# A change to a kernel

A Trainium2 kernel in raw Bass. Each change is traced through the code before it is run; then its result is given, and at the end why.

## The inputs

From the reference program:

~~~python
kernel_name = 'mk_conv_seq_d4_conv_nchw64_r4_4caf64'
~~~

The reference program's inputs, by name, type and shape:

~~~text
x: float32 [8, 16, 64, 64]
L0_conv_gn_w: float32 [16]
L0_conv_gn_b: float32 [16]
L0_conv_gate_w: float32 [16, 16]
L0_conv_gate_b: float32 [16]
L0_conv_upd_w: float32 [16, 16]
L0_conv_upd_b: float32 [16]
L1_conv_w1: float32 [96, 16]
L1_conv_g1: float32 [96]
L1_conv_b1: float32 [96]
L1_conv_m1: float32 [96]
L1_conv_v1: float32 [96]
L1_conv_wd: float32 [96, 1, 3, 3]
L1_conv_g2: float32 [96]
L1_conv_b2: float32 [96]
L1_conv_m2: float32 [96]
L1_conv_v2: float32 [96]
L1_conv_we: float32 [8, 16, 96]
L1_conv_g3: float32 [16]
L1_conv_b3: float32 [16]
L1_conv_m3: float32 [16]
L1_conv_v3: float32 [16]
L1_conv_wr: float32 [8, 16]
L1_conv_br: float32 [8]
L2_conv_w1: float32 [16, 16, 3, 3]
L2_conv_b1: float32 [16]
L2_conv_ow1: float32 [18, 16, 3, 3]
L2_conv_ob1: float32 [18]
L2_conv_g1: float32 [16]
L2_conv_be1: float32 [16]
L2_conv_w2: float32 [16, 16, 3, 3]
L2_conv_b2: float32 [16]
L2_conv_ow2: float32 [18, 16, 3, 3]
L2_conv_ob2: float32 [18]
L2_conv_g2: float32 [16]
L2_conv_be2: float32 [16]
L3_conv_centers1: float32 [16, 144]
L3_conv_gamma1: float32 [16]
L3_conv_beta1: float32 [16]
L3_conv_centers2: float32 [16, 144]
L3_conv_gamma2: float32 [16]
L3_conv_beta2: float32 [16]
~~~

## The kernel

This version passes the check below. Parts that the changes do not touch are left out, as marked.

~~~python
from contextlib import ExitStack
import numpy as np
import concourse.bass as bass
from concourse import mybir
F32 = mybir.dt.float32
I32 = mybir.dt.int32
BF16 = mybir.dt.bfloat16
ALU = mybir.AluOpType
ACT = mybir.ActivationFunctionType
AX = mybir.AxisListType
P = 128
B, C, H, W = 8, 16, 64, 64
N = H * W
CH = 512
NCH = N // CH
PIECE = N // 4
CR = CH // W
HID, NT = 96, B * 96 // P
Q = 32
NG3 = HID // Q
NGRP = B * NG3
E = 8
K = 9
PW = W + 2
PADN = PW * PW
XW = W + 4
XN = XW * XW
BLK = 16
BR = H // BLK
BPX = BR * W
QW = 16
NBK = 6
X0 = [0, 11, 22, 33, 44, 54]
WB = [11, 11, 10]
NU = len(WB)
HALO = 3
XQ = W + 2 * HALO
SLOTS = 4
NB = H // SLOTS
KR = K * SLOTS
ER = KR + 3
TW = 22
SX = W // 2
NM = NB // 2
GR = 2 * SLOTS
MROWS = GR + 2
KP = 16
ZROWS = 12
NCHUNK = NB // 2
CHUNKS = [(8 * c + 1 if c else 0, min(8 * c + 9, H)) for c in range(NCHUNK)]
CHUNK_ROWS = 9
XLIM, YLIM, XMID = 1.5, 1.0, 0.5
EPS = 1e-5
D2_EPS = 1e-12
REACH = 67
SPAN = REACH + 1
NG = 5
VEC = {}
# ... lines 59 to 65 left out
NVEC = sum(w for _, w in VEC.values())
WREP = {}
# ... lines 68 to 71 left out
NWREP = sum(w for _, w in WREP.values())
TENSOR_HALVES = ((0, 0), (0, 1), (1, 0), (2, 0), (2, 1), (3, 0), (4, 0), (5, 0), (4, 1))
VECTOR_HALVES = ((1, 1), (3, 1), (5, 1))
BLOCKS = (((1, 0), (1, 1)), ((2, 0), (2, 1)), ((3, 0),), ((3, 1),), ((4, 0),), ((4, 1), (5, 0)), ((5, 1),), (), ())
ROUTE_STEP = 2
FIRST_TAP, SECOND_TAP = 3, 6
CONST = {}
# ... lines 79 to 81 left out
    CONST[name] = (sum(w for _, w in CONST.values()), width)
NCONST = sum(w for _, w in CONST.values())
# ... lines 84 to 86 left out
    def put(name, value):
        o, w = CONST[name]
        c[:, o:o + w] = value
# ... lines 90 to 99 left out
    first = np.array(X0)[np.searchsorted(X0, x, side="right") - 1]
    tap = p % KP
    kx = np.where(tap < K, tap % 3 - 1, 0)
    ramp = (x - first)[None, :] + kx[:, None] + HALO - XMID
# ... lines 104 to 112 left out
def build(nc, x, const, entries, vectors, weights, offset_weights, hidden_weights, out):
    with ExitStack() as ctx:
        SIZE = 53200
        arena = ctx.enter_context(nc.sbuf_tensor("arena", [P, SIZE], F32))
        taken = [0]
        def place(width, at=None):
            if at is None:
                at = taken[0]
                taken[0] += width
            assert at + width <= SIZE, (at, width)
            return at
        def ap(at, dims, p0=0, pn=P):
            return bass.AP(arena, at + p0 * SIZE, [[SIZE, pn]] + [list(d) for d in dims])
        def cols(at, n, p0=0, pn=P):
            return ap(at, [[1, n]], p0, pn)
        CON = place(NCONST)
        VE = place(NVEC)
        WR = place(NWREP)
        def con(name, i=0, n=None):
            o, w = CONST[name]
            return cols(CON + o + i, w if n is None else n)
        def vec(name, i=0, n=1, pn=P):
            o, _ = VEC[name]
            return cols(VE + o + i, n, 0, pn)
        SMALL = place(800)
        small_at = [SMALL]
        def small(n):
            small_at[0] += n
            assert small_at[0] <= SMALL + 800
            return small_at[0] - n
        MATS = place(2 * P + NT * P + NGRP * Q + NT * K * Q)
        W_GATE, W_UPD, W_HID = MATS, MATS + P, MATS + 2 * P
        W_OUT = W_HID + NT * P
        W_WIDE = place(4 * Q)
        W_DIAG = W_OUT + NGRP * Q
        W_XS, W_WR = W_GATE, W_UPD
        W_GATE_X, W_UPD_X = W_DIAG, W_DIAG + P
        W_CONV = [MATS, W_DIAG]
        W_S64 = [W_OUT, W_DIAG + 2 * K * Q]
        assert 2 * K * Q <= (2 + NT) * P and K * 64 <= NGRP * Q and 2 * K * Q + K * 64 <= NT * K * Q
        BIG = taken[0]
        T_HID = [place(N) for _ in range(NT)]
        T_PAD = [place(PADN) for _ in range(4)]
        XIN = place(N)
        INS = ER * W
        GS = ER * TW
        RING = 3
        IN = BIG
        INK = 2 * KR * W
        IN_AT = (IN, IN + 2 * INS, IN + 2 * INS + INK)
        assert (NB - 1) % 3 == 0
        G = IN_AT[2] + INK
        YA = G + RING * 3 * GS
        XA = YA + N
        assert T_PAD[0] <= XA and XA + XN <= T_PAD[3]
        SAMP = XA + XN
        SPAR = 2 * GR * K * SX
        SR = GR * K * SX
        SE = SAMP + 2 * SPAR
        ZB = SE + 2 * 3 * SX
        ZROW = NBK * 64
        ZC = ZB + ZROWS * ZROW
        ZCB = CHUNK_ROWS * C
        ZCS = NBK * ZCB
        place(0, ZC + 2 * ZCS)
        XT = SAMP
        RAW = YA
        D1 = SAMP + SPAR
        NATS = 4 * CH
        assert 8 * CH <= SPAR and 2 * NATS <= min(N, SPAR)
        PROJ = T_PAD[3] + PADN - 2 * CH
        xt_d = nc.dram_tensor("columns", [2, XQ, 4, H, C], F32, kind="Internal").ap()
        off_d = nc.dram_tensor("offsets", [2, B * KP, H, W], F32, kind="Internal").ap()
        batch_d = nc.dram_tensor("offsets_by_batch", [B, NB, 2 * INS], F32, kind="Internal").ap()
        flag_d = nc.dram_tensor("reach", [P, 8], F32, kind="Internal").ap()
        psum = ctx.enter_context(nc.psum_tensor("psum", [P, 8, CH], F32))
        def ps(bank, off, n, pn=P):
            return psum[0:pn, bank, off:off + n]
        def ps_q(quadrant, bank):
            return psum[quadrant * Q:(quadrant + 1) * Q, bank, 0:CH]
        def ps_t(half, bank, off, n):
            return psum[half * 64:(half + 1) * 64, bank, off:off + n]
        def ap_ps(bank, dims, off=0):
            return bass.AP(psum, bank * CH + off, [[8 * CH, P]] + [list(d) for d in dims])
        def sem(name):
            return ctx.enter_context(nc.semaphore(name))
# ... lines 199 to 219 left out
        s_relu = sem("hidden_chunks_written")
        s_clip = sem("hidden_halves_clipped")
        s_dw, s_dwa = sem("depthwise_products_ready"), sem("depthwise_relu_written")
        s_diag = sem("diagonals_ready")
        s_hid = sem("depthwise_halves_clipped")
        s_proj, s_projn = sem("projection_ready"), sem("projection_normed")
        s_xa = sem("layer_result_in_padded_image")
        s_zp = sem("zero_columns_stored")
        s_wc, s_ws = sem("convolution_weights_loaded"), sem("sample_weights_loaded")
        s_ob = sem("offset_bias_ready")
        s_tp = sem("columns_turned")
        s_xta, s_xtv = sem("columns_copied_by_scalar"), sem("columns_copied_by_vector")
        s_xs = [sem("first_columns_stored"), sem("other_columns_stored")]
        s_zc = [sem("even_windows_loaded"), sem("odd_windows_loaded")]
        s_zv, s_za = sem("window_rows_spread_by_vector"), sem("window_rows_spread_by_scalar")
        s_cv, s_cve = sem("offset_products_ready"), sem("offsets_written")
        s_d1 = sem("offsets_bounded")
        s_ds = [sem(f"bounded_offsets_stored_{m}") for m in range(4)]
        s_in = [sem(f"offsets_loaded_{i}_of_three") for i in range(3)]
        s_ar = [sem(f"offsets_arranged_{i}_of_four") for i in range(4)]
        s_u, s_nd, s_g = sem("offset_distances_ready"), sem("y_terms_ready"), sem("tent_products_ready")
        s_un, s_se = sem("samples_ready"), sem("samples_copied")
# ... lines 242 to 254 left out
        def conv_bank(m):
            return 4 if m % 2 == 0 else 0
        HALF = N // 2
        HALF_ROWS = H // 2 + 2
        def dw_bank(step):
            return 0 if (len(TENSOR_HALVES) - 1 - step) % 2 == 0 else 4
        def blocks_before(step):
            return 2 + sum(len(blocks) for blocks in BLOCKS[:step])
        XR = T_HID[4]
        WIDE = [(t, pair, half) for t, half in VECTOR_HALVES for pair in range(4)
                if any(n // (2 * NG3) == pair for n in range(4 * t, 4 * t + 4))]
        assert len(WIDE) == 4
        def spread_pair(pair, half):
            return XR + (2 * pair + half) * CH
        STAT, MV, GV, NC_ = small(6 * NCH), small(4), small(4), small(4)
        ROUT, ROUTL = small(B * E), small(B * E)
        BN = small(3 * NT)
        B2Q = small(2 * NG3)
        GB, GBN, UB = small(1), small(1), small(1)
        NBV = 2 * NT + 1 + NG3
        BV = small(NBV)
        BT2 = small(NT)
        S3, B3 = small(1), small(1)
        WDS = small(NT * K)
        XS = small(1)
        FM = small(4 * 4 * 8)
        FMAX = small(8)
        OB = small(2)
        OBQ = small(4)
        COUNT = small(1)
        ENTRY = small(6)
        LAST = small(1)
        C2 = small(2)
        T0, T1, T2, T3, T4, T5 = T_HID
        FSEL, FW = IN_AT[2], IN_AT[2] + P
        FO = FW + P
        FN = FO + 2 * BPX
        FTY, FTX, FROW, FACC = (FN + (2 + i) * BPX for i in range(4))
        FSUM = G
        FCONV = FSUM + 2 * K
        assert FACC + BPX <= G and FCONV + 2 * K * P <= YA
        FALL = IN_AT[1]
        FKEY = FALL + P * 8
        FHIT = FKEY + K * BLK
        FATTR = FHIT + K * BLK
        FREACH = FATTR + 6 * K * BLK
        FNUMBER = FREACH + 2 * K * BLK
        FTAP = FNUMBER + K * BLK
        assert FNUMBER + 5 * K * BLK <= IN_AT[2]
        REGION = 2 * CR
        RP = REGION + 2
        PAIRN = RP * PW
# ... lines 307 to 312 left out
        W_DT = [place(K * P, SAMP), place(K * P, SAMP + K * P)]
        JUNK = SAMP + 2 * K * P
        def xa_rows(ch):
            return ap(XA + (ch * CR + 2) * XW + 2, [[XW, CR], [1, W]])
        def pad_rows(buf, row, col):
            return ap(buf + row * PW + col, [[PW, CR], [1, W]])
        def loaded(eng, at, low, high):
            return eng.value_load(cols(at, 1, 0, 1).bitcast(I32), min_val=low, max_val=high)
        def in_rows(n):
            return ER if n in (0, NB - 1) else KR
        def in_at(n, axis):
            return IN_AT[n % 3] + axis * in_rows(n) * W
        def in_count(L, n):
            return 64 * ((NB + 2 - n % 3) // 3 * L + n // 3 + 1)
        def arranged(L, n):
            return 32 * ((14 if n % 4 in (0, 3) else 12) * L + 3 * (n // 4 + 1) + (2 if n % 4 == 0 or n == NB - 1 else 0))
        def g_at(unit, d):
            return G + (unit % RING * 3 + d) * GS
        def z_at(row, blk):
            return ZB + (row - 1) % ZROWS * ZROW + blk * 64
        def fresh_rows(n):
            return (0 if n == 0 else SLOTS * n + 1), min(SLOTS * n + SLOTS + 1, H)
        def window_rows(n):
            first, end = fresh_rows(n)
            c = next(c for c, (a, b) in enumerate(CHUNKS) if a <= first < b)
            return c, ((0, 1), (1, end)) if n == 0 else ((first, end),)
        def spread_views(c, a, b, i):
            return (ap(z_at(a, 0) + i * C, [[64, NBK], [ZROW, b - a], [1, C]]),
                    ap(ZC + c % 2 * ZCS + (a - CHUNKS[c][0]) * C, [[ZCB, NBK], [C, b - a], [1, C]]))
        def spread_part(eng, c, a, b, i):
            return eng.tensor_scalar(*spread_views(c, a, b, i), con("image4", i, 1), None, ALU.mult)
        def row_parts(bank, s, rho, y, rows):
            return ((ap(YA + y * W + WB[0] * s, [[W, rows], [TW, 2], [1, WB[0]]]),
                     ap_ps(bank, [[SX, rows], [WB[0], 2], [1, WB[0]]], rho * SX)),
                    (ap(YA + y * W + 2 * TW + WB[2] * s, [[W, rows], [1, WB[2]]]),
                     ap_ps(bank, [[SX, rows], [1, WB[2]]], rho * SX + 2 * WB[0])))
        UNITS = NB * NU
        @block.sync
        def _(sp):
            for i in range(4):
                sp.dma_start(cols(XIN + i * PIECE, PIECE),
                             x.rearrange("b c h w -> (b c) (h w)")[:, i * PIECE:(i + 1) * PIECE]
                             ).then_inc(s_x[i], 16)
            sp.dma_start(cols(CON, NCONST), const).then_inc(s_const, 16)
            sp.dma_start(cols(VE, NVEC), vectors).then_inc(s_vec, 16)
            sp.dma_start(cols(WR, NWREP), weights).then_inc(s_wrep, 16)
            sp.dma_start(cols(W_HID, NT * P), hidden_weights).then_inc(s_hw, 16)
            sp.wait_ge(s_padz, 1)
            for first in (0, W + HALO):
                for r in range(2):
                    sp.dma_start(bass.AP(xt_d.tensor, (r * XQ + first) * 4 * H * C, [[H * C, 4 * HALO], [1, H * C]]),
                                 cols(T_PAD[3], H * C, 0, 4 * HALO)).then_inc(s_zp, 16)
            for pair in (0, 2):
                for ch in range(NCH):
                    sp.wait_ge(s_xsum, ch + 1)
                    sp.dma_start(cols(spread_pair(pair, ch // 4), CH, Q * (ch % 4), Q),
                                 cols(XIN + ch * CH, CH, Q * pair, Q)
                                 ).then_inc(s_xr0[ch // 4] if pair == 0 else s_xr2, 16)
            def store_offsets(L, m):
                sp.wait_ge(s_d1, 4 * L + m + 1)
                for axis in range(2):
                    for h in range(2):
                        sp.dma_start(bass.AP(off_d.tensor, axis * B * KP * N + (2 * m + h) * CH,
                                             [[N, 2 * KP], [2 * KP * N, 4], [1, CH]]),
                                     ap(D1 + m % 2 * NATS, [[CH, 4], [1, CH]], 64 * axis + Q * h, Q)
                                     ).then_inc(s_ds[m], 16)
            def arrange_batch(L, n):
                sp.wait_ge(s_ds[min(SLOTS * n + SLOTS, H - 1) // BLK], 64 * (L + 1))
                if n >= 4:
                    sp.wait_ge(s_u, NB * L + n - 3)
                elif L == 1:
                    sp.wait_ge(s_u, NB)
                def taps(ky, at, step, row, rows):
                    for axis in range(2):
                        sp.dma_start(bass.AP(batch_d.tensor, (2 * n * ER + axis * in_rows(n)) * W + at,
                                             [[2 * NB * INS, B], [step, 3], [1, rows * W]]),
                                     bass.AP(off_d.tensor, (axis * B * KP + 3 * (ky + 1)) * N + row * W,
                                             [[KP * N, B], [N, 3], [1, rows * W]])).then_inc(s_ar[n % 4], 16)
                for ky in (-1, 0, 1):
                    row = SLOTS * n - ky
                    first, end = max(row, 0), min(row + SLOTS, H)
                    at = 3 * (ky + 1) * SLOTS * W
                    taps(ky, at + (first - row) * W, SLOTS * W, first, end - first)
                    if first > row:
                        taps(ky, at, SLOTS * W, first, 1)
                    if end < row + SLOTS:
                        taps(ky, at + (end - row) * W, SLOTS * W, end - 1, 1)
                if n == 0:
                    taps(-1, KR * W, W, 0, 1)
                if n == NB - 1:
                    taps(1, KR * W, W, H - 1, 1)
            sp.wait_ge(s_c1, NCH * NT)
            sp.dma_start(cols(W_CONV[0], 2 * K * Q), offset_weights[0, :, 0:2 * K * Q]).then_inc(s_wc, 16)
            sp.wait_ge(s_proj, NCH)
            sp.dma_start(cols(W_S64[0], K * 64), offset_weights[0, :, 2 * K * Q:]).then_inc(s_ws, 16)
            for L in range(2):
                store_offsets(L, 0)
                arrange_batch(L, 0)
                arrange_batch(L, 1)
                arrange_batch(L, 2)
                store_offsets(L, 1)
                store_offsets(L, 2)
                arrange_batch(L, 3)
                store_offsets(L, 3)
                arrange_batch(L, 4)
                sp.wait_ge(s_am, L + 1)
                sp.dma_start(flag_d, cols(FMAX, 8)).then_inc(s_fd, 16)
                for n in range(4, NB):
                    if n + 1 < NB:
                        arrange_batch(L, n + 1)
                sp.wait_ge(s_fd, 16 * (L + 1))
                sp.wait_ge(s_g, UNITS * L + NU * (NB - 2))
                sp.dma_start(cols(FALL, P * 8, 0, 1),
                             flag_d.rearrange("p k -> (p k)").unsqueeze(0)).then_inc(s_fb, 16)
                sp.dma_start(cols(FNUMBER, 5 * K * BLK, 0, 1),
                             entries.rearrange("k q -> (k q)").unsqueeze(0)).then_inc(s_fb, 16)
                if L == 0:
                    sp.dma_start(cols(W_CONV[1], 2 * K * Q + K * 64), offset_weights[1]).then_inc(s_wc, 16)
            for ch in range(NCH):
                sp.wait_ge(s_res, ch + 1)
                sp.dma_start(out.rearrange("b c h w -> (b c) (h w)")[:, ch * CH:(ch + 1) * CH],
                             cols(OUT3 + ch * CH, CH)).then_inc(s_out, 16)
            sp.wait_ge(s_out, 16 * NCH)
        @block.vector
        def _(dve):
            v = nc.vector
            count = [0]
            def link(ins):
                count[0] += 1
                ins.then_inc(s_v, 1)
                dve.wait_ge(s_v, count[0])
            def chunk_stats(src, ch):
                return v.bn_stats(cols(STAT + 6 * ch, 6), cols(src + ch * CH, CH))
            def channel_stats(shift=None):
                link(v.bn_aggr(cols(MV, 2), cols(STAT, 6 * NCH)))
                if shift is not None:
                    link(v.tensor_tensor(cols(MV, 1), cols(MV, 1), shift, ALU.add))
                v.scalar_tensor_tensor(cols(MV + 1, 1), cols(MV, 1), cols(MV, 1), cols(MV + 1, 1), ALU.mult,
                                       ALU.add).then_inc(s_stat, 1)
# ... lines 452 to 477 left out
            def by_image(at, name, width):
                o, _ = CONST["same_image"]
                return v.tensor_tensor(ap(at, [[width, B], [1, width]]),
                                       ap(WR + WREP[name][0], [[0, B], [1, width]]),
                                       ap(CON + o, [[C, B], [0, width]]), ALU.mult)
# ... lines 483 to 533 left out
            link(v.memset(cols(OBQ, 4), 0.0))
            for axis in range(2):
                ins = v.tensor_scalar(cols(OBQ + 2 * axis, 2, 64 * axis, 64), cols(OB, 2, 64 * axis, 64), 0.25, None,
                                      ALU.mult)
            ins.then_inc(s_ob, 1)
            for t in range(NT):
                v.tensor_tensor(ap(W_DIAG + t * K * Q, [[Q, K], [1, Q]]),
                                ap(CON + CONST["ident_q"][0], [[0, K], [1, Q]]),
                                ap(WDS + t * K, [[1, K], [0, Q]]), ALU.mult).then_inc(s_diag, 1)
            def clip_hidden(t, half):
                first, end = (0, HALF_ROWS) if half == 0 else (HALF_ROWS, PW)
                dve.wait_ge(s_relu, NCH * t + (5 if half == 0 else NCH))
                part = cols(T_PAD[t % 4] + first * PW, (end - first) * PW)
                v.tensor_scalar(part, part, 6.0, None, ALU.min).then_inc(s_clip, 1)
            def clip_depthwise(step):
                t, half = TENSOR_HALVES[step]
                dve.wait_ge(s_dwa, 4 * step + 4)
                part = cols(T_HID[t] + half * HALF, HALF)
                v.tensor_scalar(part, part, 6.0, None, ALU.min).then_inc(s_hid, 1)
            def depthwise(t, half, first, end):
                if first == 0:
                    dve.wait_ge(s_clip, 2 * t + 2)
# ... lines 556 to 563 left out
                if end == K:
                    v.tensor_scalar(acc, acc, 0.0, 6.0, ALU.max, ALU.min).then_inc(s_dvd, 1)
            def pool_channels():
                dve.wait_ge(s_xsum, NCH)
                link(v.tensor_reduce(cols(XS, 1), cols(XIN, N), AX.X, ALU.add))
                v.tensor_tensor(ap(W_WR, [[E, B], [1, E]]), ap(WR + WREP["wr"][0], [[0, B], [1, E]]),
                                ap(CON + CONST["same_image"][0], [[C, B], [0, E]]), ALU.mult)
                v.tensor_copy(cols(W_XS, P), ap(XS, [[0, P]])).then_inc(s_pool_w, 1)
            def bias_route():
                dve.wait_ge(s_route, 1)
                v.scalar_tensor_tensor(ap(ROUTL, [[E, B], [1, E]]),
                                       ap_ps(dw_bank(ROUTE_STEP + 1), [[E, B], [1, E]]), 1.0 / N,
                                       ap(VE + VEC["br"][0], [[0, B], [1, E]]), ALU.mult, ALU.add).then_inc(s_rl, 1)
# ... lines 577 to 639 left out
                                ap(XIN + ch * CH, [[W, CR], [1, W]]), ALU.add).then_inc(s_xa, 1)
            def copy_columns(L, g_):
                dve.wait_ge(s_tp, 8 * L + g_ + 1)
                v.tensor_copy(ap(XT + 4 * g_ * C, [[C, 4], [H // 2 * C, B], [1, C]]),
                              ap_ps(g_, [[P, 4], [C, B], [1, C]])).then_inc(s_xtv, 1)
            def bound_offsets(L, m):
                dve.wait_ge(s_cve, 16 * L + 4 * m + 4)
                if m >= 2:
                    dve.wait_ge(s_ds[m - 2], 64 * (L + 1))
                raw, d1 = RAW + m % 2 * NATS, D1 + m % 2 * NATS
                link(v.tensor_scalar(cols(d1, NATS), cols(raw, NATS), con("minus_limit"), con("limit"), ALU.max,
                                     ALU.min))
                v.tensor_tensor(ap(d1, [[W, 4 * 8], [1, W]], 0, 64), ap(d1, [[W, 4 * 8], [1, W]], 0, 64),
                                ap(CON + CONST["ramp"][0], [[0, 4 * 8], [1, W]], 0, 64), ALU.add).then_inc(s_d1, 1)
            def reach(L, m):
                ins = v.tensor_reduce(cols(FM + m * 32, 32), ap(RAW + m % 2 * NATS, [[W, 32], [1, W]]), AX.X, ALU.max,
                                      apply_absolute_value=True)
                ins.then_inc(s_red, 1)
                if m == 3:
                    dve.wait_ge(s_red, 4 * (L + 1))
                    v.tensor_reduce(cols(FMAX, 8), ap(FM, [[1, 8], [8, 16]]), AX.X, ALU.max).then_inc(s_am, 1)
            def batch(L, n):
                rows = in_rows(n)
                tx, ty = in_at(n, 0), in_at(n, 1)
                dve.wait_ge(s_u, NB * L + n + 1)
                link(v.tensor_scalar(cols(tx, rows * W), cols(tx, rows * W), 1.0, 1.0, ALU.min, ALU.subtract))
                for u in range(NU):
# ... lines 667 to 671 left out
                    v.scalar_tensor_tensor(term(1), term(1), 1.0, part(tx), ALU.subtract, ALU.mult)
                    v.scalar_tensor_tensor(term(2), part(ty), 0.0, part(tx), ALU.min, ALU.mult).then_inc(s_g, 1)
                    if u == 1 and 1 <= n < NB - 1:
                        spread_windows(L, n + 1)
            def spread_windows(L, n):
                c, parts = window_rows(n)
                dve.wait_ge(s_zc[c % 2], 64 * (NCHUNK // 2 * L + c // 2 + 1))
                dve.wait_ge(s_un, UNITS * L + NU * max(n - 1, 0))
                for a, b in parts:
                    for i in range(2):
                        ins = spread_part(v, c, a, b, i)
                ins.then_inc(s_zv, 1)
            def add_shared_rows(L, j):
                dve.wait_ge(s_yc, NM * L + j + 1)
                for s in range(2):
                    for own, new in row_parts(4 + 2 * (j % 2) + s, s, 0, GR * j - 1, 2):
                        ins = v.tensor_tensor(own, own, new, ALU.add)
                ins.then_inc(s_yd, 1)
            def far_link(ins, last=False):
                ins.then_inc(s_fc, 1)
                if last:
                    dve.wait_ge(s_fc, dve.snap(far_chain) + 1)
                dve.reg_add(far_chain, far_chain, 1)
                if not last:
                    dve.wait_ge(s_fc, dve.snap(far_chain))
# ... lines 697 to 700 left out
            def far_block(L):
# ... lines 702 to 727 left out
                v.tensor_tensor(ap(FW, [[C, B], [1, C]]),
                                ap(WR + WREP[f"cw{L}"][0] + kx * C + ky * (3 * C), [[0, B], [1, C]]),
                                ap(CON + CONST["same_image"][0], [[C, B], [0, C]]), ALU.mult).then_inc(s_rw, 1)
                dve.reg_add(far_done, far_done, 1)
                dve.wait_ge(s_ro, dve.snap(far_done))
# ... lines 733 to 744 left out
                def tent_before_relu(dst, off, i):
                    far_link(v.tensor_scalar(cols(dst, BPX), cols(off, BPX), -1.0, step_at(i + 1), ALU.mult, ALU.add))
                    far_link(v.scalar_tensor_tensor(cols(dst, BPX), cols(off, BPX), step_at(i - 1), cols(dst, BPX),
                                                    ALU.subtract, ALU.min))
                far_link(v.memset(cols(FACC, BPX), 0.0), last=True)
                def row_of_neighbours(at_, j, first, end, sign):
                    tent_before_relu(FTY, at_, j)
                    far_link(v.tensor_scalar(cols(FTY, BPX), cols(FTY, BPX), 0.0, None, ALU.max))
# ... lines 753 to 796 left out
            def far_samples(L, many):
                with dve.If(many > 0):
                    with dve.Fori(0, many):
                        far_block(L)
            def distance_weights(L):
                o = WR + WREP[f"dt{L}"][0]
                link(v.tensor_scalar(cols(o, K * C), cols(o, K * C), -2.0, None, ALU.mult))
                v.tensor_tensor(ap(W_DT[L], [[P, K], [C, B], [1, C]]), ap(o, [[C, K], [0, B], [1, C]]),
                                ap(CON + CONST["same_image"][0], [[0, K], [C, B], [0, C]]),
                                ALU.mult).then_inc(s_dw3, 1)
                link(v.tensor_tensor_reduce(cols(JUNK, K * C), cols(WR + WREP[f"cn{L}"][0], K * C),
                                            cols(WR + WREP[f"cn{L}"][0], K * C), 1.0, 0.0, ALU.mult, ALU.add,
                                            cols(C2 + L, 1)))
# ... lines 810 to 846 left out
            def distance(L):
# ... lines 848 to 856 left out
                for c in range(2):
                    for i in range(4):
                        dve.wait_ge(s_dp, NCH * L + 4 * c + i + 1)
                        v.tensor_scalar(cols(D3 + (2 * i + c) * CH, CH), ps(4 * c + i, 0, CH), cols(C2 + L, 1), D2_EPS,
                                        ALU.add, ALU.max).then_inc(s_d2, 1)
                    for i in range(4):
                        dve.wait_ge(s_dist, NCH * L + 4 * c + i + 1)
# ... lines 864 to 869 left out
            def copy_lower_borders():
                dve.wait_ge(s_hp, 2)
                for j in range(3):
                    ins = v.tensor_copy(ap(XP3 + (RP - 1) * PW + 1, [[PAIRN, 4], [1, W]], Q * j, Q),
                                        psum[Q * j:Q * (j + 1), 4 + j + 1, 4 * W:8 * W].rearrange(
                                            "p (i w) -> p i w", w=W))
                ins.then_inc(s_hv, 1)
# ... lines 877 to 887 left out
        def _(act):
            a = nc.scalar
            def deviation(n):
                act.wait_ge(s_var, n + 1)
                a.activation(cols(GV + 3, 1), cols(GV + 2, 1), ACT.Sqrt).then_inc(s_std, 1)
# ... lines 893 to 912 left out
            def hidden(t, half, bank):
                if t == 3:
                    act.wait_ge(s_zp, 64)
                if t >= 4:
                    act.wait_ge(s_dw, 4 + 4 * max(step for step, part in enumerate(TENSOR_HALVES) if part[0] == t - 4))
                    act.wait_ge(s_dvd, sum(part[0] <= t - 4 for part in VECTOR_HALVES))
                for i in range(4):
                    ch = 4 * half + i
                    act.wait_ge(s_c1, NCH * t + ch + 1)
                    a.activation(pad_rows(T_PAD[t % 4], ch * CR + 1, 1), ap_ps(bank + i, [[W, CR], [1, W]]),
                                 ACT.Relu, bias=cols(BN + NT + t, 1), scale=cols(BN + t, 1)).then_inc(s_relu, 1)
            def depthwise_relu(step):
                t, half = TENSOR_HALVES[step]
                for i in range(4):
                    act.wait_ge(s_dw, 4 * step + i + 1)
                    if t == NT - 1:
                        act.wait_ge(s_wo, 1)
                    a.activation(cols(T_HID[t] + half * HALF + i * CH, CH), ps(dw_bank(step) + i, 0, CH), ACT.Relu,
                                 bias=cols(B2Q + (4 * t + i) % NG3, 1)).then_inc(s_dwa, 1)
# ... lines 932 to 946 left out
            def copy_columns(L, g_):
                act.wait_ge(s_tp, 8 * L + g_ + 1)
                a.activation(ap(XT + 4 * g_ * C, [[C, 4], [H // 2 * C, B], [1, C]]),
                             ap_ps(g_, [[P, 4], [C, B], [1, C]]), ACT.Copy).then_inc(s_xta, 1)
            def copy_offsets(L, m):
                if m >= 2:
                    act.wait_ge(s_red, 4 * L + m - 1)
                    act.wait_ge(s_d1, 4 * L + m - 1)
                for i in range(4):
                    act.wait_ge(s_cv, 16 * L + 4 * m + i + 1)
                    a.activation(cols(RAW + m % 2 * NATS + i * CH, CH), ps(conv_bank(m) + i, 0, CH), ACT.Identity,
                                 bias=cols(OB + L, 1)).then_inc(s_cve, 1)
            def spread_windows(L, n):
                c, parts = window_rows(n)
                act.wait_ge(s_zc[c % 2], 64 * (NCHUNK // 2 * L + c // 2 + 1))
                act.wait_ge(s_un, UNITS * L + NU * max(n - 1, 0))
                for a, b in parts:
                    for i in (2, 3):
                        ins = nc.scalar.activation(*spread_views(c, a, b, i), ACT.Copy, scale=con("image4", i, 1))
                ins.then_inc(s_za, 1)
            def distances(L, n):
                act.wait_ge(s_in[n % 3], in_count(L, n))
                tx = cols(in_at(n, 0), in_rows(n) * W)
                a.activation(tx, tx, ACT.Abs, bias=con("minus_q")).then_inc(s_u, 1)
            def y_terms(L, unit):
                n, u = divmod(unit, NU)
                if unit >= RING:
                    act.wait_ge(s_un, UNITS * L + unit - RING + 1)
                part = ap(in_at(n, 1) + u * TW, [[W, in_rows(n)], [1, 2 * WB[u]]])
                term = lambda d: ap(g_at(unit, d), [[TW, in_rows(n)], [1, 2 * WB[u]]])
                a.activation(term(0), part, ACT.Copy, scale=-1.0)
                a.activation(term(1), part, ACT.Abs).then_inc(s_nd, 1)
# ... lines 979 to 992 left out
            def copy_rows(L, j):
                rho = 1 if j == 0 else 2
                y = GR * j - 1 + rho
                act.wait_ge(s_ct, NM * L + j + 1)
                for s in range(2):
                    for own, new in row_parts(4 + 2 * (j % 2) + s, s, rho, y, min(GR * j + GR + 1, H) - y):
                        ins = a.activation(own, new, ACT.Copy)
                ins.then_inc(s_yc, 1)
            act.wait_ge(s_ob, 1)
            for L in range(2):
                act.wait_ge(s_xa, NCH * (L + 1))
                copy_offsets(L, 0)
                for g_ in (0, 2, 4, 6):
                    copy_columns(L, g_)
                copy_offsets(L, 1)
                copy_offsets(L, 2)
                distances(L, 0)
                for unit in range(RING - 1):
                    y_terms(L, unit)
                copy_offsets(L, 3)
                y_terms(L, RING - 1)
                spread_windows(L, 0)
                distances(L, 1)
                spread_windows(L, 1)
                act.wait_ge(s_xs[0], 64 * (L + 1))
                act.wait_ge(s_xs[1], 64 * (L + 1))
                for unit in range(UNITS):
                    if unit == 2 * NU:
# ... lines 1021 to 1071 left out
        def _(pe):
            t_ = nc.tensor
            def group_sums(n, mask):
                pe.wait_ge(s_stat, n + 1)
                t_.matmul(ps(0, 0, 2), con(mask), cols(MV, 2), start=True, stop=True).then_inc(s_grp, 1)
            pe.wait_ge(s_const, 16)
            group_sums(0, "same_pair")
# ... lines 1079 to 1097 left out
            def first_hidden():
                for ch in range(NCH):
                    pe.wait_ge(s_xsum, ch + 1)
                    t_.matmul(ps(dw_bank(ch // 4) + ch % 4, 0, CH), cols(W_HID, P), cols(XIN + ch * CH, CH), start=True,
                              stop=True).then_inc(s_c1, 1)
# ... lines 1103 to 1116 left out
            def route(bank):
                pe.wait_ge(s_pool_w, 1)
                t_.matmul(ps(bank, 0, B * E), cols(W_XS, P), cols(W_WR, B * E), start=True, stop=True).then_inc(s_route, 1)
# ... lines 1120 to 1173 left out
            for half in range(2):
                pe.wait_ge(s_hid, 1 + max(step for step, part in enumerate(TENSOR_HALVES) if part[1] == half))
                project(half)
            far_done = pe.alloc_register("far_done_by_tensor")
            pe.reg_mov(far_done, 0)
            for L in range(2):
                def convolve(m):
                    pe.wait_ge(s_xa, NCH * L + max(min(2 * m + 3, NCH), 4))
                    for t in range(K):
                        for i in range(4):
# ... lines 1184 to 1192 left out
                def turn_columns(g_):
                    for r in range(4 * g_, 4 * g_ + 4):
                        for half in range(2):
                            ins = t_.matmul(ps_t(half, g_, r % 4 * P, P), cols(XA + (half * H // 2 + r + 2) * XW + 2, W),
                                            con("ident"), start=True, stop=True)
                    ins.then_inc(s_tp, 1)
                def sample(unit):
# ... lines 1200 to 1202 left out
                    if u == 0:
                        pe.wait_ge(s_zv, NB * L + n + 1)
                        pe.wait_ge(s_za, NB * L + n + 1)
                    if unit >= 2:
                        pe.wait_ge(s_se, UNITS * L + unit - 1)
# ... lines 1208 to 1224 left out
                    ins.then_inc(s_un, 1)
                def contract(j, first=0, end=K):
                    if first == 0:
                        pe.wait_ge(s_se, UNITS * L + 2 * NU * (j + 1))
# ... lines 1229 to 1250 left out
                for g_ in range(8):
                    if g_ == 4:
                        pe.wait_ge(s_cve, 16 * L + 4)
                    turn_columns(g_)
                pe.wait_ge(s_xta, 4 * L + 2)
# ... lines 1256 to 1259 left out
                convolve(2)
                pe.wait_ge(s_cve, 16 * L + 8)
                convolve(3)
                pe.wait_ge(s_cve, 16 * (L + 1))
                pe.wait_ge(s_ws, 16)
                for unit in range(UNITS):
# ... lines 1266 to 1293 left out
            def move_borders():
                pe.wait_ge(s_x3, 4)
                for row, step, at in ((REGION, 1, 0), (1, -1, 4 * W)):
                    for j in range(4):
                        if 0 <= j + step < 4:
                            ins = t_.matmul(psum[Q * (j + step):Q * (j + step + 1), 4 + j, at:at + 4 * W],
                                            cols(CON + CONST["ident"][0] + Q * j, Q, Q * j, Q),
                                            ap(XP3 + row * PW + 1, [[PAIRN, 4], [1, W]], Q * j, Q),
                                            start=True, stop=True)
                    ins.then_inc(s_hp, 1)
            def distances(L):
                def image(row, i, j):
                    if L == 0:
                        return ap(XA + (REGION * j + row + 1) * XW + 1, [[XW, CR], [1, W]], Q * i, Q)
                    return ap(XP3 + j * PAIRN + row * PW, [[PW, CR], [1, W]], Q * i, Q)
                def sums(row, i, j):
                    return cols(HS3 + ((REGION * j if L == 0 else RP * j) + row) * W, CH, Q * i, Q)
                for c in range(2):
                    for k in range(K):
                        for i in range(4):
                            for j in range(4):
                                at = image(CR * c + k // 3, i, j)
                                at = bass.AP(at.tensor, at.offset + k % 3, at.ap)
                                t_.matmul(ps_q(j, 4 * c + i), cols(W_DT[L] + k * P + Q * i, Q, Q * i, Q), at,
                                          start=(k == 0), stop=False)
                    if c == 0:
                        pe.wait_ge(s_box, L + 1)
                    for ky in range(3):
                        for i in range(4):
                            for j in range(4):
                                ins = t_.matmul(ps_q(j, 4 * c + i),
                                                cols(CON + CONST["same_image"][0] + Q * i, Q, Q * i, Q),
                                                sums(CR * c + ky, i, j), start=False, stop=(ky == 2))
                            if ky == 2:
                                ins.then_inc(s_dp, 1)
# ... lines 1329 to 1340 left out
        def _(pool):
# ... lines 1342 to 1352 left out
            def store_columns(L, part):
                first, end = ((0, 20), (20, 32))[part]
                groups = (3, 2) if part == 0 else (4, 4)
                pool.wait_ge(s_xta, 4 * L + groups[0])
                pool.wait_ge(s_xtv, 4 * L + groups[1])
                for half in range(2):
                    for r in range(2):
                        g.dma_start(bass.AP(xt_d.tensor, ((r * XQ + HALO) * 4 * H + half * H // 2 + first) * C,
                                             [[4 * H * C, W], [H * C, 4], [1, (end - first) * C]]),
                                     ap(XT + r * 4 * H // 2 * C + first * C, [[H // 2 * C, 4], [1, (end - first) * C]],
                                        64 * half, 64)).then_inc(s_xs[part], 16)
            def load_windows(L, c):
                pool.wait_ge(s_xs[0], 64 * (L + 1))
                if c >= 2:
                    pool.wait_ge(s_xs[1], 64 * (L + 1))
                    pool.wait_ge(s_zv, NB * L + 2 * (c - 1))
                    pool.wait_ge(s_za, NB * L + 2 * (c - 1))
                first, end = CHUNKS[c]
                for r in range(2):
# ... lines 1372 to 1376 left out
            def load_batch(L, n):
                pool.wait_ge(s_ar[n % 4], arranged(L, n))
                if n >= 3:
                    pool.wait_ge(s_g, UNITS * L + NU * (n - 2))
                for half in range(2):
                    for r in range(2):
                        g.dma_start(cols(in_at(n, 0), 2 * in_rows(n) * W, 64 * r + 32 * half, 32),
                                    bass.AP(batch_d.tensor, 2 * (4 * r * NB + n) * INS,
                                            [[0, QW // 2], [2 * NB * INS, 4], [1, 2 * in_rows(n) * W]])
                                    ).then_inc(s_in[n % 3], 16)
            for pair in (1, 3):
                for ch in range(NCH):
                    pool.wait_ge(s_xsum, ch + 1)
                    g.dma_start(cols(spread_pair(pair, ch // 4), CH, Q * (ch % 4), Q),
                                cols(XIN + ch * CH, CH, Q * pair, Q)
                                ).then_inc(s_xr1[ch // 4] if pair == 1 else s_xr3, 16)
            pool.wait_ge(s_zp, 64)
            for L in range(2):
                store_columns(L, 0)
# ... lines 1396 to 1408 left out
def layout(i):
# ... lines 1410 to 1413 left out
    def vec(name, value):
        o, w = VEC[name]
        vectors[:, o:o + w] = value.reshape(P, w)
    def wrep(name, value):
        o, w = WREP[name]
        weights[:, o:o + w] = value.reshape(P, w)
    per_channel = lambda a: np.tile(f(a), B)
# ... lines 1421 to 1427 left out
    by_tile = lambda a: np.tile(f(a), (B,) + (1,) * (f(a).ndim - 1)).reshape(NT, P, -1).transpose(1, 0, 2)
# ... lines 1429 to 1431 left out
    for name in ("g2", "b2", "m2", "v2"):
        vec(name + "q", np.tile(f(i["L1_conv_" + name]).reshape(NG3, Q).T, (P // Q, 1)))
    vec("br", np.tile(f(i["L1_conv_br"]), (P, 1)))
# ... lines 1435 to 1439 left out
    per_image = lambda a: np.tile(f(a), (B, 1))
# ... lines 1441 to 1443 left out
    wrep("we", np.tile(f(i["L1_conv_we"]).transpose(2, 0, 1).reshape(NG3, Q, E * C).transpose(1, 0, 2).reshape(Q, -1),
# ... lines 1445 to 1450 left out
        for axis in range(2):
# ... lines 1452 to 1461 left out
    for t in range(NT):
        for j in range(4):
            image, group = divmod(4 * t + j, NG3)
            rows = np.arange(P) // C == image if t == 0 else np.arange(P) // C % 2 == image % 2
            hidden_weights[rows, t, j] = np.tile(w1[Q * group:Q * (group + 1)].T, (rows.sum() // C, 1))
    return vectors, weights, offset_weights, hidden_weights.reshape(P, NT * P)
def kernel(**inputs):
# ... lines 1469 to 1475 left out
    args = [nc.dram_tensor(k, a.shape, F32, kind="ExternalInput").ap() for k, a in arrays.items()]
    args.append(nc.dram_tensor("out_0", (B, C, H, W), F32, kind="ExternalOutput").ap())
# ... lines 1478 to 1481 left out
~~~

## The check

Each version is built for the chip and then run in the instruction-level simulator with its race detector on. The run must end, and the outputs must be finite and agree with the reference within bounds. A version can fail by a data race, a semaphore race, a deadlock, NaN or inf, wrong values, a read of memory that it has not written, or a refusal by the build. The simulator fills memory that was never written with NaN and refuses most reads of bytes that still belong to an earlier tile. The race detector takes semaphore waits and drains, with what follows from them, as order. Queue order serves between TensorE's matmuls and transposes, except in the row-tile case below; on another engine it does not order a compute instruction's write after an earlier compute instruction's read, whatever the distance. It also counts as data races, when nothing orders them, two engines on one PSUM bank and 32-partition quadrant, reads included; two matmuls from different row tiles of one tiling mode into one bank and quadrant; and two Pool instructions in which different Q7 cores both read or both write the same 16 partitions, the cores being counted from each operand's start partition. A wait on an engine's compute instruction covers its earlier compute instructions. Most reads of SBUF or PSUM bytes last written under another tensor's name are refused, padding included.

## Change 1, to the kernel above

~~~diff
--- before.py
+++ after.py
@@ -182,7 +182,7 @@
         assert 8 * CH <= SPAR and 2 * NATS <= min(N, SPAR)
         PROJ = T_PAD[3] + PADN - 2 * CH
         xt_d = nc.dram_tensor("columns", [2, XQ, 4, H, C], F32, kind="Internal").ap()
-        off_d = nc.dram_tensor("offsets", [2, B * KP, H, W], F32, kind="Internal").ap()
+        off_d = nc.dram_tensor("offsets", [2, B * KP, H + 2, W], F32, kind="Internal").ap()
         batch_d = nc.dram_tensor("offsets_by_batch", [B, NB, 2 * INS], F32, kind="Internal").ap()
         flag_d = nc.dram_tensor("reach", [P, 8], F32, kind="Internal").ap()
         psum = ctx.enter_context(nc.psum_tensor("psum", [P, 8, CH], F32))
@@ -224,7 +224,7 @@
         s_hid = sem("depthwise_halves_clipped")
         s_proj, s_projn = sem("projection_ready"), sem("projection_normed")
         s_xa = sem("layer_result_in_padded_image")
-        s_zp = sem("zero_columns_stored")
+        s_zp, s_oz = sem("zero_columns_stored"), sem("zero_rows_of_offsets_stored")
         s_wc, s_ws = sem("convolution_weights_loaded"), sem("sample_weights_loaded")
         s_ob = sem("offset_bias_ready")
         s_tp = sem("columns_turned")
@@ -325,7 +325,7 @@
         def in_count(L, n):
             return 64 * ((NB + 2 - n % 3) // 3 * L + n // 3 + 1)
         def arranged(L, n):
-            return 32 * ((14 if n % 4 in (0, 3) else 12) * L + 3 * (n // 4 + 1) + (2 if n % 4 == 0 or n == NB - 1 else 0))
+            return 32 * ((13 if n % 4 in (0, 3) else 12) * L + 3 * (n // 4 + 1) + (1 if n % 4 == 0 or n == NB - 1 else 0))
         def g_at(unit, d):
             return G + (unit % RING * 3 + d) * GS
         def z_at(row, blk):
@@ -347,6 +347,7 @@
                     (ap(YA + y * W + 2 * TW + WB[2] * s, [[W, rows], [1, WB[2]]]),
                      ap_ps(bank, [[SX, rows], [1, WB[2]]], rho * SX + 2 * WB[0])))
         UNITS = NB * NU
+        PLANE = (H + 2) * W
         @block.sync
         def _(sp):
             for i in range(4):
@@ -362,6 +363,10 @@
                 for r in range(2):
                     sp.dma_start(bass.AP(xt_d.tensor, (r * XQ + first) * 4 * H * C, [[H * C, 4 * HALO], [1, H * C]]),
                                  cols(T_PAD[3], H * C, 0, 4 * HALO)).then_inc(s_zp, 16)
+            for axis in range(2):
+                for row in (0, H + 1):
+                    sp.dma_start(bass.AP(off_d.tensor, axis * B * KP * PLANE + row * W, [[PLANE, B * KP], [1, W]]),
+                                 cols(T_PAD[0], W)).then_inc(s_oz, 16)
             for pair in (0, 2):
                 for ch in range(NCH):
                     sp.wait_ge(s_xsum, ch + 1)
@@ -372,8 +377,8 @@
                 sp.wait_ge(s_d1, 4 * L + m + 1)
                 for axis in range(2):
                     for h in range(2):
-                        sp.dma_start(bass.AP(off_d.tensor, axis * B * KP * N + (2 * m + h) * CH,
-                                             [[N, 2 * KP], [2 * KP * N, 4], [1, CH]]),
+                        sp.dma_start(bass.AP(off_d.tensor, axis * B * KP * PLANE + W + (2 * m + h) * CH,
+                                             [[PLANE, 2 * KP], [2 * KP * PLANE, 4], [1, CH]]),
                                      ap(D1 + m % 2 * NATS, [[CH, 4], [1, CH]], 64 * axis + Q * h, Q)
                                      ).then_inc(s_ds[m], 16)
             def arrange_batch(L, n):
@@ -386,17 +391,10 @@
                     for axis in range(2):
                         sp.dma_start(bass.AP(batch_d.tensor, (2 * n * ER + axis * in_rows(n)) * W + at,
                                              [[2 * NB * INS, B], [step, 3], [1, rows * W]]),
-                                     bass.AP(off_d.tensor, (axis * B * KP + 3 * (ky + 1)) * N + row * W,
-                                             [[KP * N, B], [N, 3], [1, rows * W]])).then_inc(s_ar[n % 4], 16)
+                                     bass.AP(off_d.tensor, (axis * B * KP + 3 * (ky + 1)) * PLANE + (row + 1) * W,
+                                             [[KP * PLANE, B], [PLANE, 3], [1, rows * W]])).then_inc(s_ar[n % 4], 16)
                 for ky in (-1, 0, 1):
-                    row = SLOTS * n - ky
-                    first, end = max(row, 0), min(row + SLOTS, H)
-                    at = 3 * (ky + 1) * SLOTS * W
-                    taps(ky, at + (first - row) * W, SLOTS * W, first, end - first)
-                    if first > row:
-                        taps(ky, at, SLOTS * W, first, 1)
-                    if end < row + SLOTS:
-                        taps(ky, at + (end - row) * W, SLOTS * W, end - 1, 1)
+                    taps(ky, 3 * (ky + 1) * SLOTS * W, SLOTS * W, SLOTS * n - ky, SLOTS)
                 if n == 0:
                     taps(-1, KR * W, W, 0, 1)
                 if n == NB - 1:
@@ -405,6 +403,7 @@
             sp.dma_start(cols(W_CONV[0], 2 * K * Q), offset_weights[0, :, 0:2 * K * Q]).then_inc(s_wc, 16)
             sp.wait_ge(s_proj, NCH)
             sp.dma_start(cols(W_S64[0], K * 64), offset_weights[0, :, 2 * K * Q:]).then_inc(s_ws, 16)
+            sp.wait_ge(s_oz, 64)
             for L in range(2):
                 store_offsets(L, 0)
                 arrange_batch(L, 0)
@@ -643,14 +642,18 @@
                 v.tensor_copy(ap(XT + 4 * g_ * C, [[C, 4], [H // 2 * C, B], [1, C]]),
                               ap_ps(g_, [[P, 4], [C, B], [1, C]])).then_inc(s_xtv, 1)
             def bound_offsets(L, m):
-                dve.wait_ge(s_cve, 16 * L + 4 * m + 4)
                 if m >= 2:
                     dve.wait_ge(s_ds[m - 2], 64 * (L + 1))
                 raw, d1 = RAW + m % 2 * NATS, D1 + m % 2 * NATS
-                link(v.tensor_scalar(cols(d1, NATS), cols(raw, NATS), con("minus_limit"), con("limit"), ALU.max,
-                                     ALU.min))
-                v.tensor_tensor(ap(d1, [[W, 4 * 8], [1, W]], 0, 64), ap(d1, [[W, 4 * 8], [1, W]], 0, 64),
-                                ap(CON + CONST["ramp"][0], [[0, 4 * 8], [1, W]], 0, 64), ALU.add).then_inc(s_d1, 1)
+                parts = ((0, 1), (1, 2), (2, 3), (3, 4)) if m == 0 else ((0, 4),)
+                for first, end in parts:
+                    at, n = d1 + first * CH, (end - first) * CH
+                    dve.wait_ge(s_cve, 16 * L + 4 * m + end)
+                    link(v.tensor_scalar(cols(at, n), cols(raw + first * CH, n), con("minus_limit"), con("limit"),
+                                         ALU.max, ALU.min))
+                    ins = v.tensor_tensor(ap(at, [[W, n // W], [1, W]], 0, 64), ap(at, [[W, n // W], [1, W]], 0, 64),
+                                          ap(CON + CONST["ramp"][0], [[0, n // W], [1, W]], 0, 64), ALU.add)
+                ins.then_inc(s_d1, 1)
             def reach(L, m):
                 ins = v.tensor_reduce(cols(FM + m * 32, 32), ap(RAW + m % 2 * NATS, [[W, 32], [1, W]]), AX.X, ALU.max,
                                       apply_absolute_value=True)
@@ -1007,11 +1010,10 @@
                 copy_offsets(L, 1)
                 copy_offsets(L, 2)
                 distances(L, 0)
-                for unit in range(RING - 1):
+                for unit in range(RING):
                     y_terms(L, unit)
+                spread_windows(L, 0)
                 copy_offsets(L, 3)
-                y_terms(L, RING - 1)
-                spread_windows(L, 0)
                 distances(L, 1)
                 spread_windows(L, 1)
                 act.wait_ge(s_xs[0], 64 * (L + 1))
~~~

### Trace

1. Hunks in order.
- `off_d` becomes `[2, B*KP, H + 2, W]`, with a spare row on each side of every plane.
- A new semaphore `s_oz` is added.
- `arranged` changes 14 to 13 and 2 to 1.
- `PLANE = (H + 2) * W` is added.
- Four new DMAs on SP read `cols(T_PAD[0], W)` and write rows 0 and H+1 of every `off_d` plane, each raising `s_oz`.
- `store_offsets` uses pitch PLANE and starts one row later.
- `taps` reads with pitch PLANE and `row + 1`; the edge pieces of `arrange_batch` go.
- SP waits `s_oz` 64 before the L loop.
- `bound_offsets` splits m = 0 into four parts (RAW, D1, `s_cve`, `s_d1`).
- On ACT, `y_terms` 2 and `spread_windows(L, 0)` move before `copy_offsets(L, 3)`.

2. DRAM geometry. PLANE = 66·64 = 4224 and B·KP = 128, so off_d holds 2·128·4224 elements. The zero stores go to `axis*128*4224 + row*64` with row 0 or 65, pattern `[[4224,128],[1,64]]`, against a source of 128 by 64. The shapes match and the last element is inside. `store_offsets` with m = 3, h = 1 starts at 64 + 7·512 = 3648 and ends at 4160, which is the start of row 65. It touches neither zero row. Its dims, 32, 4 and 512, agree with D1's 32 partitions, 4 and 512.

3. Taps. For n = 0 and ky = 1, row = -1, so plane row 0 is read, then rows 1, 2 and 3. For n = 0 and ky = -1, row = 1 gives plane rows 2..5. For n = 7 and ky = 0, row = 28 gives plane rows 29..32. For n = 15 and ky = -1, row = 61 gives plane rows 62..65, the last being the zero row. All stay in the plane. The extra taps for n = 0 and 15 read real rows 0 and 63. The zero rows are written under off_d's name, and SP waits `s_oz` ≥ 64 = 4·16 before any tap.

4. Counts. An ordinary batch now makes 3 calls, each with 2 DMAs of 16, so 96. Batches 0 and 15 make 4 calls, 128. Class 0 (n = 0, 4, 8, 12) totals 4+3+3+3 = 13 calls, class 3 (3, 7, 11, 15) 3+3+3+4 = 13, the others 12. `arranged(0, 0)` = 32·4, `arranged(0, 4)` = 32·(6+1), `arranged(0, 15)` = 32·(12+1), `arranged(1, 3)` = 32·(13+3). Each is met exactly by the issued DMAs.

5. Values. The unused edge slots formerly held a copy of a border row and now hold 0, in both axes. They belong to output rows -1 and 64. `row_parts` copies only up to H. How `contract` and `sample` treat those slots is left out, so no fault is claimed; the inputs there are finite.

6. `bound_offsets(L, 0)`. Part 0 waits `s_cve` 16L+1, part 1 16L+2, the last 16L+4. `copy_offsets` raises `s_cve` once per 512-column chunk in that order, so every RAW part is written before it is read. Each clamp goes through `link` before its in-place ramp add on the same columns; n // W = 8 rows matches the ramp view. The final increment on the last add gives `s_d1` one count, covering the earlier adds of the same engine by the stated check. Parts of D1 are disjoint, so nothing else on this engine conflicts.

7. ACT order. Could the moved `spread_windows(L, 0)` wait on something that needs `copy_offsets(L, 3)`? It waits `s_zc[0]` ≥ 64(4L+1) and `s_un` ≥ 48L. `load_windows(L, 0)` waits `s_xs[0]`, fed by `store_columns(L, 0)`, which wants `s_xta` 4L+3 and `s_xtv` 4L+2. The four ACT column copies precede. The Pool's order between is left out, and so is DVE's. PE's `turn_columns` runs before the last convolve. The printed part shows no cycle. `y_terms` 2 takes ring slot 2, and unit 2 < RING brings no further wait; its data arrived with `s_in[0]`, already awaited in `distances(L, 0)`.

8. The zero source. The new DMAs read `cols(T_PAD[0], W)`: 128 partitions, columns 0..63 of padded row 0. SP has waited `s_padz` ≥ 1; whether that covers T_PAD[0] as well as T_PAD[3] is in left-out lines. Who writes these bytes later? `hidden` writes through `pad_rows(T_PAD[t % 4], ch * CR + 1, 1)`, at its lowest row 1, so offset 67 and above. That misses columns 0..63.

9. `clip_hidden` does not miss them. For half 0, `first, end = (0, HALF_ROWS)` and `part = cols(T_PAD[t % 4] + first * PW, (end - first) * PW)`. HALF_ROWS = 34, so t = 0 reads and writes T_PAD[0] columns 0..2243, in place, row 0 included. The value stays 0, but it is a write of bytes that the four DMAs read.

10. Is that write ordered after the DMA reads? Its wait is `s_relu` ≥ 5. `s_relu` comes from ACT after `s_c1` ≥ 5; `s_c1` comes from PE's `first_hidden` after `s_xsum`, using W_HID and XIN. These trace to the x load and the weight loads, none of which is the zero store. `s_oz` is a new name and its only wait is `sp.wait_ge(s_oz, 64)`, placed after `s_c1` 48 and `s_proj` 8. SP's earlier position orders only issue: the DMA runs on its own engines.

11. Could another DMA's completion serve? The pair-0 and pair-2 spreads follow the zero stores on SP and raise `s_xr0` and `s_xr2`. The Trainium skill's DMA page says completion is not FIFO per issuing engine, so a later DMA's count proves nothing about the earlier one. Besides, t = 0 is computed from XIN directly. The existing reads of T_PAD[3] have a guard, `if t == 3: act.wait_ge(s_zp, 64)`, which holds the later clip of T_PAD[3] behind them. T_PAD[0] has no such guard, and the `s_zp` wait comes only at t = 3 and names other DMAs. The t = 4 clip of T_PAD[0] lacks an `s_oz` wait too.

12. Weighing. Geometry, counts, the split clamp and the visible ACT reorder hold. The unordered pair is the SP DMA read of T_PAD[0] row 0 against VectorE's in-place `min` over rows 0..33. It stands in the happens-before relation whatever the timing, and comes early, long before the offsets. The numbers would stay right, since both hold 0, but the race detector should refuse the pair. The forecast is a data race; a deadlock from hidden Pool or DVE order is a distant second.

Verdict before the run: it fails with a data race (chance of passing: 10 in 100).

### Result

The version failed with a data race.

~~~text
RaceCondition: Single-core race (core 0)
WRITE(arena) without proper synchronization with prior op READ(arena) that updates zero_rows_of_offsets_stored to 64, but this WRITE only waited on zero_rows_of_offsets_stored >= 0. The prior op is SDMA packets on HWDGE queue of SP (qSPDynamicHW) engines 0,1,2,3,4,5,6,7,8,9,10,11,12,13,14,15 (#15 on engine 0).
Prior Instruction I-68 :  SP DMACopy out=[dt.float32@offsets_set+544832:[[4224, 128], [1, 64]]] in=[dt.float32@arena_set+31291:[[53200, 128], [1, 64]]] queue=qSPDynamicHW mode=Copy oob_is_err=True cce_op=AluOpType.bypass single_packet=False ant_dge_precooked=True  update:S[zero_rows_of_offsets_stored]+=16
Current Instruction I-601 : DVE TensorScalarPtr wait:S[hidden_chunks_written]>=5 out=[dt.float32@arena_set+31291:[[53200, 128], [1, 2244]]] in=[dt.float32@arena_set+31291:[[53200, 128], [1, 2244]], 6] op0=AluOpType.min reverse0=False op1=AluOpType.bypass reverse1=False apply_transpose=False is_tensor_scalar_addr=False is_scalar_tensor_tensor=False is_tensor_tensor_scan=False negate_second_output=False  update:S[hidden_halves_clipped]++1
~~~

## Trying a fix

Steps 9 to 11 found this. I-68 reads arena columns 31291 to 31354, row 0 of `T_PAD[0]`, and brings `s_oz` to 64; I-601 is `clip_hidden(0, 0)`, 2244 columns from 31291, behind only `s_relu` >= 5. VectorE must wait for all four reads before that clip.

~~~diff
--- before.py
+++ after.py
@@ -542,4 +542,6 @@
             def clip_hidden(t, half):
                 first, end = (0, HALF_ROWS) if half == 0 else (HALF_ROWS, PW)
+                if t == 0:
+                    dve.wait_ge(s_oz, 64)
                 dve.wait_ge(s_relu, NCH * t + (5 if half == 0 else NCH))
                 part = cols(T_PAD[t % 4] + first * PW, (end - first) * PW)
~~~

The wait counts all four 16-count DMAs, so the clips at t = 0 and every later VectorE write follow their reads; `hidden` starts at row 1 and misses them. The zero stores need only `s_padz` and SP's earlier issues, so a cycle is unlikely. Later reuse of these bytes already has to follow the clip. What remains is the earlier ACT spread, whose Pool and VectorE partners are left out, and the zeroed edge slots. Chance of passing: 83 in 100.

The patched version passed the check.

The pass confirms that the wait closes the pair and builds no deadlock; the patched version was not run on a chip. It cures the ordering fault and keeps the whole change. It gives up the freedom of VectorE's first clip to start before the four stores land; the repeat at half 1 adds no order. Reading `T_PAD[3]` and waiting for `s_oz` before its clip is another place to mend.

## Why change 1 failed

The deciding rule comes from the check: a compute instruction's write needs a wait, or what follows from waits and drains, that covers a DMA's earlier read of the same bytes. The Trainium skill's DMA page likewise takes only the full completion count as the end of a DMA.

In the printed lines of the kernel before the change, no DMA reads `T_PAD[0]` by that name.

On a chip the clip replaces 0 with min(0, 6) = 0, so the DMA would fetch the same bytes either way: only the checker objects (not run).

The trace in hindsight. Steps 9 and 10 decided it. Step 11 is false where it says that a later DMA's count proves nothing about the earlier one. Within one ring a later packet's write comes after an earlier packet's read, so the full count of a later DMA that uses the same 16 engines does show that these reads are over. What does rule out `s_xr0` and `s_xr2` is the other reason in that step: t = 0 is computed from `XIN` directly, so the chain behind `s_relu` >= 5 does not pass through the spreads. Recounting gives 13 calls for classes 0 and 3, `arranged(1, 3)` = 32·16 and 4160 as the end of the last store, all as written.

The patched version passes in the simulator, which settles the doubts there: zero edge slots (step 5), the moved ACT work (step 7), and whether T_PAD[0] was zeroed in time (step 8). Those three rested partly on left-out lines. The t = 4 clip named in step 11 needs no wait of its own: it follows the t = 0 clip on VectorE.

To carry over. When a new DMA borrows a zero border as its source, list every instruction that writes a span containing it, in-place clips that leave the value unchanged included, and check that each is ordered after that DMA's reads: by its full completion count, or by another completion that is itself ordered after those reads.
